# A change to a kernel

A Trainium2 kernel in raw Bass. Each change is traced through the code before it is run; then its result is given, and at the end why.

## The inputs

From the reference program:

~~~python
kernel_name = 'mk_sandwich_d2_jaxref_r8_f634f7'
~~~

The reference program's inputs, by name, type and shape:

~~~text
L0_attn_x: float32 [2, 512, 256]
L0_attn_rms_w: float32 [256]
L0_attn_wq: float32 [256, 256]
L0_attn_bq: float32 [256]
L0_attn_wk: float32 [256, 256]
L0_attn_bk: float32 [256]
L0_attn_wv: float32 [256, 256]
L0_attn_bv: float32 [256]
L0_attn_wo: float32 [256, 256]
L0_attn_bo: float32 [256]
L0_ffn_router_w: float32 [8, 256]
L0_ffn_down_w: float32 [8, 16, 256]
L0_ffn_up_w: float32 [8, 256, 16]
L1_attn_wq: float32 [256, 256]
L1_attn_wk: float32 [256, 256]
L1_attn_wv: float32 [256, 256]
L1_attn_wo: float32 [256, 256]
L1_attn_lq1: float32 [32]
L1_attn_lk1: float32 [32]
L1_attn_lq2: float32 [32]
L1_attn_lk2: float32 [32]
L1_ffn_router_w: float32 [256, 64]
L1_ffn_router_bias: float32 [64]
L1_ffn_wg: float32 [64, 256, 64]
L1_ffn_wu: float32 [64, 256, 64]
L1_ffn_wd: float32 [64, 64, 256]
L1_ffn_swg: float32 [2, 256, 256]
L1_ffn_swu: float32 [2, 256, 256]
L1_ffn_swd: float32 [2, 256, 256]
~~~

## The kernel

This version passes the check below. Parts that the changes do not touch are left out, as marked.

~~~python
from contextlib import ExitStack
import numpy as np
import concourse.bass as bass
from concourse import mybir
P = 128
B, S, D = 2, 512, 256
TOK = B * S
NT = TOK // P
TB = S // P
KT = D // P
HEADS0, HD0 = 16, 16
ROT = HD0 // 2
MAPS = 16
HEADS1, HD1 = 8, 32
HH = HD1 // 2
E0, I0 = 8, 16
E1, F1, TOPK1 = 64, 64, 4
SH, HS = 2, 256
EPS = 1e-5
RMS_EPS1 = 1.1920929e-07
LAMBDA_INIT = 0.2
NEG = -1.0e30
SLOT = (32, 64)
GROUPS = (4, 8)
CHUNKS = ((0,), (1, 3), (2,))
OFF = {0: 0, 1: 0, 3: S - P, 2: 0}
WIDTH = tuple(max(OFF[j] + S - P * j for j in tiles) for tiles in CHUNKS)
NCH = len(CHUNKS)
QSTEPS = 2 * NCH
QUADS = MAPS // 4
PSLOTS = 4
STEPS = QUADS * QSTEPS
WEIGH_AT = (5, 7, 8)
SUM_AT, TAKE_AT = 9, 10
LAST_STEP = STEPS - QSTEPS + TAKE_AT
NORMS = [(0, 0), (0, 1)] + [(k, b) for b in (0, 1) for k in (1, 2, 3, 4)] + \
        [(k, b) for b in (0, 1) for k in (5, 6)] + [(7, 0), (7, 1)]
TURNS = [(0, 0), (0, 1)] + [(k, b) for b in (0, 1) for k in (1, 2)] + [(3, 0), (3, 1)]
MAX_BANKS = 3
TURN_AT = ((9, 3), (17, 2), (25, 1), (26, 0))
MAX_STEPS = 27
def max_beside_ops():
    ops, narrow = [], 0
    for step in range(MAX_STEPS):
        free = 2 - 2 * (step % 2)
        if step < STEPS:
            tile, n = TB - 1 - step // 8, step % 8
            ops += [(step, "max", tile, 4 * (n // 2) + free + a) for a in range(2)]
            if step % 3 == 2:
                ops += [(step, "max", 0, 2 * narrow + a) for a in range(2)]
                narrow += 1
        ops += [(step, "turn", tile, None) for at, tile in TURN_AT if at == step]
    return ops
BESIDE = max_beside_ops()
LAST_HEAD = {tile: max(k for k, op in enumerate(BESIDE) if op[1:3] == ("max", tile)) for tile in range(TB)}
MAX_NO = [sum(op[1] == "max" for op in BESIDE[:k]) for k in range(len(BESIDE))]
TURN_NO = [sum(op[1] == "turn" for op in BESIDE[:k]) for k in range(len(BESIDE))]
# ... lines 58 to 62 left out
SHARED_AT = {OUT1: (0,), OUT1 + TB: (1, 2), ROUTE + 1: (3,)}
AT_ONCE = 3
NSB = SH * HS // P
UP_BANK = (0, 2, 4, 0, 2, 0, 2, 0)
UP_AFTER = {3: 0, 4: 1, 5: 3, 6: 4, 7: 5}
PAIRS = E1 // 2
NTILE = -(-(TOK * TOPK1 + PAIRS * (P - 1)) // P // 8) * 8
U = 8
LAG_GU, LAG_TA, LAG_D = 1, 3, 5
NBODY = NTILE // U
RING = 24
LEAD = 8
OWN = NT
MAGIC = 12582912.0
def opening():
# ... lines 78 to 91 left out
    for i in range(TB):
        for pair in range(HEADS0 // 2):
            yield "pair", HEADS0 // 2 * i + pair
            for at, kind, n in between[i]:
                if at == pair:
                    yield kind, n
    yield "again", TB - 1
def build(nc, x, rms_w, wqkv0, bqkv0, wo0, bo0, wrd0, up0, wqkv1, wo1, lvec, router1, rbias1, wgu1, wd1,
          wsgu, wsd, rope, ident_in, mask_in, before_in, out, h_dram, y_dram):
    f32, f32r, bf16, f16 = mybir.dt.float32, mybir.dt.float32r, mybir.dt.bfloat16, mybir.dt.float16
    u32, i32 = mybir.dt.uint32, mybir.dt.int32
    ALU, ACT, AX = mybir.AluOpType, mybir.ActivationFunctionType, mybir.AxisListType
    ctx = ExitStack()
    with ctx:
        def sb(name, shape, dt=f32):
            return ctx.enter_context(nc.sbuf_tensor(name, shape, dt))
        def at(name, offset, shape, dt):
            return nc.alloc_sbuf_tensor_at(name, shape, dt, offset=offset)
        def sem(name):
            return ctx.enter_context(nc.semaphore(name))
        X = sb("X", [P, NT, D])
        H = sb("H", [P, NT, D])
        XN = sb("XN", [P, NT, D])
        XT = sb("XT", [P, B, KT, S])
        QK = sb("QK", [P, 2, 2 * D])
        RA = sb("RA", [P, 2 * D])
        RB = sb("RB", [P, 2 * D])
# ... lines 119 to 123 left out
        base = nc.lookup_mloc(arena).addr
        QT = at("QT", base, [P, B, 8, S], f32r)
        KTr = at("KTr", base + 4 * 8192, [P, B, 8, S], f32r)
        PR = at("PR", base + 8 * 8192, [P, PSLOTS, 4, S], f32)
        RT = arena[:, 4 * 4096:4 * 4096 + D]
        MASKQ = XN[:, TB:TB + 2, :].rearrange("p t c -> p (t c)")
        MSK = [XN[:, 2 * r:2 * r + 2, :].rearrange("p t c -> p (t c)") for r in range(2)]
        WGU = arena[:, 0:E1 * KT * P]
        WD = arena[:, E1 * KT * P:E1 * KT * P + E1 // 2 * D]
        VA = sb("VA", [P, NT, HEADS0, 32])
        V1 = VA[:, :, :, :].rearrange("p t h c -> p t (h c)")[:, :, 0:D]
        OT = sb("OT", [P, 4, S])
        ones32 = sb("ones32", [P, 32])
        ident = sb("ident", [P, P])
# ... lines 138 to 169 left out
        NA, NB = KP0[:, 0, :], KP0[:, 1, :]
        q0 = QP0[:, :, :, :].rearrange("p b t c -> p (b t c)")
        XG = q0[:, 0:U * D].rearrange("p (r c) -> p r c", r=U)
        XGT = q0[:, U * D:U * D + 4 * D].rearrange("p (r c) -> p r c", r=4)
        Y = q0[:, U * D + 4 * D:U * D + 8 * D].rearrange("p (r c) -> p r c", r=4)
        kf = KP0[:, :, :].rearrange("p r c -> p (r c)")
        A = kf[:, 0:4 * P].rearrange("p (r c) -> p r c", r=4)
        AT = kf[:, 4 * P:8 * P].rearrange("p (r c) -> p r c", r=4)
        SG = RB[:, :].rearrange("p (r c) -> p r c", r=4)
        vf = VA[:, :, :, :].rearrange("p t h c -> p (t h c)")
        halfv = NT * TOPK1 * E1 // 2
        OHB = [vf[:, 2 * b * halfv:(2 * b + 1) * halfv].rearrange("p (t k e) -> p t k e", t=TB, k=TOPK1)
               for b in range(B)]
        PRDB = [vf[:, (2 * b + 1) * halfv:(2 * b + 2) * halfv].rearrange("p (t k e) -> p t k e", t=TB, k=TOPK1)
                for b in range(B)]
        NC = NT * TOPK1
        LO1 = [vf[:, (2 * b + 1) * halfv:(2 * b + 2) * halfv].bitcast(f16).rearrange("p (n c) -> p n c", n=NC // 2)
               for b in range(B)]
        HI1 = wq_sb[:, :, :].rearrange("p k c -> p (k c)").bitcast(f16).rearrange(
            "p (n c) -> p n c", n=NC)
        XGR = [XG[:, r, :] for r in range(U)] + [vf[:, r * D:(r + 1) * D] for r in range(RING - U)]
        wqf = wq_sb[:, :, :].rearrange("p k c -> p (k c)")
        CG = [wqf[:, r * D:(r + 1) * D] for r in range(6)] + [wo_sb[:, r, :] for r in range(KT)] + \
             [XGR[(NTILE - RING + r) % RING] for r in range(RING)]
        WSGU = q0[:, U * D:U * D + 8 * D].rearrange("p (n c) -> p n c", n=NSB)
        WSD = QK[:, :, :].rearrange("p a c -> p (a c)").rearrange("p (n c) -> p n c", n=NSB)
        SACT = [[OT[:, 2 * n + h, :] if n < 2 else
                 XN[:, 4 * h + 2 * (n - 2):4 * h + 2 * (n - 1), :].rearrange("p a c -> p (a c)") for h in range(B)]
                for n in range(NSB)]
        UPART = {u: H[:, 2 * (u - AT_ONCE):2 * (u - AT_ONCE) + 2, :].rearrange("p t c -> p (t c)") if u < 2 * NSB - 1 else RA[:, :]
                 for u in range(AT_ONCE, 2 * NSB)}
        MKF = kf[:, 4 * P:8 * P].rearrange("p (t e) -> p t e", e=E1)
        MK = sb("MK", [P, NT, E1], bf16)
        before = sb("before", [P, P], bf16)
        onesb = sb("onesb", [P, P], bf16)
        ones64 = sb("ones64", [P, E1])
        iota16 = sb("iota16", [P, P], f16)
        iotaf = RA[:, P:2 * P]
        tokid = sb("tokid", [P, NT])
        tile_no = sb("tile_no", [P, 1])
        count2, slots2, upto, past, step2 = (bqkv_sb[:, PAIRS * a:PAIRS * (a + 1)] for a in range(5))
        slot0 = bqkv_sb[:, 5 * PAIRS:7 * PAIRS].rearrange("p (g a) -> p g a", a=2)
        slot8 = sb("slot8", [P, NT, 8])
        hi = sb("hi", [P, NC])
        hi16 = sb("hi16", [P, NC], f16)
        lo16 = sb("lo16", [P, NC], f16)
        wk = sb("wk", [P, NC])
        wsum = sb("wsum", [P, 2 * NT])
# ... lines 218 to 220 left out
        ediag = sb("ediag", [P, P], bf16)
        spare = bqkv_sb[:, 7 * PAIRS:7 * PAIRS + NTILE]
        next_slot = sb("next_slot", [P, 1])
        spread = sb("spread", [P, 1])
        odd = sb("odd", [P, 2, NTILE])
        tmax = sb("tmax", [P, TOPK1])
        unread = sb("unread", [1, TOPK1])
        tlast = sb("tlast", [TOPK1, 1])
        TABS = sb("TABS", [TOPK1, 1], i32)
        nb = sb("nb", [P, NT])
        TABG = sb("TABG", [1, NTILE + 2 * U], i32)
        TABW = sb("TABW", [1, NTILE + 2 * U], i32)
        PSUM = ctx.enter_context(nc.psum_tensor("PSUM", [P, 8, 512], f32))
        def bank(n, k=1):
            return PSUM[:, n:n + k, :].rearrange("p a c -> p (a c)")
# ... lines 236 to 308 left out
        s_tok = sem("s_tok")
        s_idx = sem("s_idx")
        s_hd = [sem(f"s_hd{b}") for b in range(B)]
        s_wgu = sem("s_wgu")
        s_wd = sem("s_wd")
        s_ws = sem("s_ws")
# ... lines 315 to 318 left out
        s_tx = sem("s_tx")
        s_xe = sem("s_xe")
        s_gup = sem("s_gup")
        s_sgs = sem("s_sgs")
        s_a = sem("s_a")
        s_ta = sem("s_ta")
        s_ate = sem("s_ate")
        s_d = sem("s_d")
        s_ye = sem("s_ye")
        s_st = [sem(f"s_st{r}") for r in range(4)]
        s_yq = [sem(f"s_yq{q}") for q in range(3)]
        s_yg = [sem(f"s_yg{c}") for c in range(NT)]
# ... lines 331 to 345 left out
        def slot(l, m):
            if l == 0:
                return m // 4, 32 * (m % 4)
            head, part = m // 2, m % 2
            return 2 * (head // 2) + part, 64 * (head % 2)
        def tunits(l):
            return [(a, 4 * n) for a in (0, 1) for n in range(GROUPS[l] // 4)]
        MUNITS = [(i, n) for i in range(TB) for n in range(HEADS0)]
        def max_ops(step):
            return [(k, kind, tile, head) for k, (at, kind, tile, head) in enumerate(BESIDE) if at == step]
        def max_bank(k):
            return bank(5 + k % MAX_BANKS)
        def weigh_bank(b, q):
            return bank(4 + q % 2 if b else 4)
        def turn_bank(c, n):
            return bank(6 + n)
        def project_banks0(c):
            return (2, 3) if c == 1 else (4, 5)
        def norm_no(k, b):
            return NORMS.index((k, b)) + 1
        def turn_no(k, b):
            return TURNS.index((k, b)) + 1
        def map_of(l, n):
            q, c = n // 4, n % 4
            return n if l == 0 else 2 * (4 * (q // 2) + c) + q % 2
        def high_parts(sc, did, settle, qp, kp, rq, rk, d):
            did(sc.activation(qp[:, :, 0:d].bitcast(f32r), rq, ACT.Copy))
            did(sc.activation(kp[:, :, 0:d].bitcast(f32r), rk, ACT.Copy))
            did(sc.activation(qp[:, :, d:2 * d].bitcast(f32r), rq, ACT.Copy))
            did(sc.activation(kp[:, :, 2 * d:3 * d].bitcast(f32r), rk, ACT.Copy), s_hi)
        def high_parts1(sc, did, qp, kp, rq, rk, d):
            did(sc.activation(qp[:, :, 0:d].bitcast(f32r), rq, ACT.Copy))
            did(sc.activation(kp[:, :, 0:d].bitcast(f32r), rk, ACT.Copy), s_hi)
        def more_high_parts1(dv, did, qp, kp, rq, rk, d):
            did(dv.tensor_copy(qp[:, :, d:2 * d].bitcast(f32r), rq))
            did(dv.tensor_copy(kp[:, :, 2 * d:3 * d].bitcast(f32r), rk), s_hi2)
        def low_parts(pool, qp, kp, rq, rk, d):
            pool.tensor_tensor(qp[:, :, 2 * d:3 * d], rq, qp[:, :, 0:d], ALU.subtract)
            pool.tensor_tensor(kp[:, :, d:2 * d], rk, kp[:, :, 0:d], ALU.subtract).then_inc(s_pad, 1)
        def parts0(c):
            qp = QP0[:, c // TB, c % TB, :].rearrange("p (h c) -> p h c", c=32)
            kp = KP0[:, c % 2, :].rearrange("p (h c) -> p h c", c=32)
            ra = QK[:, 1, c % 2 * D:(c % 2 + 1) * D].rearrange("p (h f) -> p h f", f=ROT)
            return qp, kp, ra[:, 0:16, :], ra[:, 16:32, :], ROT
        def parts1(c):
            qp = QKP1[:, c % 2, 1, :].rearrange("p (h c) -> p h c", c=64)
            kp = QKP1[:, c % 2, 0, :].rearrange("p (h c) -> p h c", c=64)
            q16 = QK[:, c % 2, :].rearrange("p (m d) -> p m d", d=HH)
            return qp, kp, q16[:, 0:16, :], q16[:, 16:32, :], HH
        def at_step(step):
            q, r = divmod(step, QSTEPS)
            return q, r // 2, r % 2
        def weighs_at(step):
            for r, chunk in zip(WEIGH_AT, range(NCH)):
                q, rest = divmod(step - r, QSTEPS)
                if not rest and 0 <= q < QUADS:
                    return q, chunk
            return None
        def quad_at(step, at):
            q, rest = divmod(step - at, QSTEPS)
            return q if not rest and 0 <= q < QUADS else None
        def weighed(at, q):
            return NCH * (QUADS * at + q + 1)
        @block.sync
        def _(sp):
            sp.dma_start(X[:, 0:TB, :], x[0:S, :].rearrange("(t p) d -> p t d", p=P)).then_inc(s_x0, 16)
            sp.dma_start(ident[:, :], ident_in).then_inc(s_id, 16)
            sp.dma_start(X[:, TB:NT, :], x[S:TOK, :].rearrange("(t p) d -> p t d", p=P)).then_inc(s_x, 16)
            sp.dma_start(rms_sb[:, :], rms_w).then_inc(s_wc, 16)
# ... lines 415 to 440 left out
            for n in range(4):
                e = slice(8 * n, 8 * (n + 1))
                sp.dma_start(WGU[:, n * 4096:(n + 1) * 4096].rearrange("p (e c) -> p e c", e=8),
                             wgu1[e, :, :].rearrange("e p c -> p e c")).then_inc(s_wgu, 16)
            sp.wait_ge(s_xn, turn_no(3, 1))
            sp.dma_start(h_dram[S:TOK, :].rearrange("(t p) d -> p t d", p=P), XN[:, TB:NT, :]).then_inc(s_hd[1], 16)
# ... lines 447 to 449 left out
            def store(i, m, row):
                sp.wait_ge(s_ye, i + 1)
                sp.dma_start(row, Y[:, m % 4, :]).then_inc(s_st[m % 4], 16)
            y_rows = y_dram.rearrange("(j m p) d -> j m p d", m=U, p=P)
            with sp.Fori(0, NBODY) as j:
                for m in range(U):
                    store(U * j + m, m, y_rows[bass.ds(j, 1), m].rearrange("a p d -> (a p) d"))
            for r in range(4):
                sp.wait_ge(s_st[r], 16 * NTILE // 4)
            for c in range(NT):
                sp.wait_ge(s_tfin, c + 1)
# ... lines 461 to 463 left out
        def _(pool):
# ... lines 465 to 471 left out
            pool.memset(KP0[:, :, :].rearrange("p r (h c) -> p r h c", c=32)[:, :, :, 3 * ROT:3 * ROT + 2], 1.0).then_inc(s_pool, 1)
            pool.iota(iota_f[:, :], [[1, E1]], base=0, channel_multiplier=0,
                      allow_small_or_imprecise_dtypes=True)
            pool.iota(iotaf[:, :], [[1, P]], base=1, channel_multiplier=0,
                      allow_small_or_imprecise_dtypes=True)
            pool.iota(tokid[:, :], [[P, NT]], base=-TOK, channel_multiplier=1,
                      allow_small_or_imprecise_dtypes=True)
            pool.iota(spread[:, :], [[1, 1]], base=-TOK, channel_multiplier=TOK // P,
                      allow_small_or_imprecise_dtypes=True)
            pool.iota(next_slot[:, :], [[1, 1]], base=1, channel_multiplier=P,
                      allow_small_or_imprecise_dtypes=True)
            pool.iota(tile_no[:, :], [[1, 1]], base=0, channel_multiplier=1,
                      allow_small_or_imprecise_dtypes=True).then_inc(s_pool, 1)
            for c in range(NT):
                pool.wait_ge(s_hi, c + 1)
                low_parts(pool, *parts0(c))
            def keep_past(l, b, step):
                at = 2 * l + b
                q, chunk, half = at_step(step)
                tiles = PR[:, (NCH * (QUADS * at + q) + chunk) % PSLOTS, 2 * half:2 * half + 2, :]
                pool.wait_ge(s_p, at * STEPS + step + 1)
                for j in CHUNKS[chunk]:
                    diag = tiles[:, :, OFF[j]:OFF[j] + P]
                    ins = pool.affine_select(diag, diag, [[0, 2], [1, P]], ALU.is_ge, 0.0, base=0, channel_multiplier=-1)
                ins.then_inc(s_mk, 1)
            def after0(b, step):
                i = step - PREP - 2
                if 0 <= i < TB:
                    c = b * TB + i
                    pool.wait_ge(s_hi, NT + c + 1)
                    low_parts(pool, *parts1(c))
            def attend(l, b, beside, steps):
                for step in range(max(STEPS, steps)):
                    if step < STEPS:
                        keep_past(l, b, step)
                    if step < steps:
                        beside(step)
# ... lines 509 to 512 left out
            for b in range(B):
                pool.wait_ge(s_hd[b], 16)
            pool.wait_ge(s_idx, 1)
            for i in range(NTILE):
                if i == U:
# ... lines 518 to 524 left out
            for j in range(NC):
                k, c = TOPK1 - 1 - j // NT, j % NT
                if c == 0:
                    _, stored = nc.values_load_multi_w_load_instructions(
                        TABS[k:k + 1, 0:1], engines=[mybir.EngineType.Pool], min_val=16, max_val=16 * NTILE // 4)
                    for r in range(4):
                        pool.wait_ge(s_st[r], stored[0])
                    pool.tensor_tensor(unread[:, k:k + 1], unread[:, k:k + 1], unread[:, k:k + 1], ALU.add)
                if j < OWN:
# ... lines 534 to 541 left out
        def _(pe):
            def turn_tokens(k, b, first):
                pe.wait_ge(s_xn, turn_no(k, b))
                for kt in range(KT):
                    for i in range(TB):
                        mm = pe.transpose(bank(first + kt)[:, i * P:(i + 1) * P],
                                          XN[:, b * TB + i, kt * P:(kt + 1) * P], ident[:, :])
                mm.then_inc(s_xtps, 1)
            def project_qk(b, i, qk):
                for kt in range(KT):
                    pe.matmul(qk, XT[:, b, kt, i * P:(i + 1) * P], wq_sb[:, kt, 0:2 * D],
                              start=(kt == 0), stop=(kt == KT - 1))
            def project_v(b, i, v):
                for kt in range(KT):
                    mm = pe.matmul(v[:, 0:D], XT[:, b, kt, i * P:(i + 1) * P],
                                   wq_sb[:, kt, 2 * D:3 * D], start=(kt == 0), stop=(kt == KT - 1))
                mm.then_inc(s_qkv, 1)
# ... lines 559 to 571 left out
            def maxima(b, i, n, o):
                g, row = slot(0, n)
                nk = (i + 1) * P
                pe.matmul(o[:, 0:nk], QT[row:row + 32, b, g, i * P:(i + 1) * P], KTr[row:row + 32, b, g, 0:nk],
                          start=True, stop=True).then_inc(s_mps, 1)
            def turn_again(b, i, o, no):
                pe.wait_ge(s_neg, b * TB + no + 1)
                for g in range(4):
                    mm = pe.transpose(o[:, g * P:(g + 1) * P], QP0[:, b, i, g * P:(g + 1) * P], ident[:, :])
                mm.then_inc(s_rqps, 1)
            def weigh(l, b, q, chunk):
# ... lines 583 to 585 left out
                if c and chunk == 0:
                    pe.wait_ge(s_pve, c if l or c <= QUADS else c - 1)
                for j in CHUNKS[chunk]:
                    for ones in range(1 + l):
# ... lines 590 to 601 left out
            def scores(l, b, step):
                c = (2 * l + b) * STEPS + step
                if c >= 2:
                    pe.wait_ge(s_p, c - 1)
                q, chunk, half = at_step(step)
                for j in CHUNKS[chunk]:
                    for k in (2 * half, 2 * half + 1):
                        g, row = slot(l, map_of(l, 4 * q + k))
                        mm = pe.matmul(bank(k)[:, OFF[j]:OFF[j] + S - j * P], KTr[row:row + SLOT[l], b, g, j * P:(j + 1) * P],
                                       QT[row:row + SLOT[l], b, g, j * P:S], start=True, stop=True)
                mm.then_inc(s_sc, 1)
            def attend(l, b, beside, steps):
                for step in range(max(LAST_STEP + 1, steps)):
                    if step < STEPS:
                        scores(l, b, step)
                    if beside is max_beside and step < steps:
                        beside(step)
                    if weighs_at(step):
                        weigh(l, b, *weighs_at(step))
                    if beside is not max_beside and step < steps:
                        beside(step)
            def max_beside(step):
                for k, kind, tile, head in max_ops(step):
                    if k >= MAX_BANKS:
                        if BESIDE[k - MAX_BANKS][1] == "max":
                            pe.wait_ge(s_mrd, len(MUNITS) + MAX_NO[k - MAX_BANKS] + 1)
                        else:
                            pe.wait_ge(s_rq, TB + TURN_NO[k - MAX_BANKS] + 1)
                    if kind == "max":
                        maxima(1, tile, head, max_bank(k))
                    else:
                        turn_again(1, tile, max_bank(k), TURN_NO[k])
# ... lines 634 to 734 left out
            def shared_down(c):
                for n in range(NSB):
                    mm = pe.matmul(bank(c // 2)[:, c % 2 * D:(c % 2 + 1) * D],
                                   SACT[n][c // TB][:, c % TB * P:(c % TB + 1) * P], WSD[:, n, :],
                                   start=(n == 0), stop=(n == NSB - 1))
                mm.then_inc(s_sd, 1)
# ... lines 741 to 831 left out
            for n in range(NC):
                if n == 8:
                    pe.wait_ge(s_tmax, 1)
                    pe.transpose(bank(7)[0:TOPK1, 2 * P:3 * P], tmax[:, :], ident[:, :]).then_inc(s_tmps, 1)
                if n == 16:
                    pe.wait_ge(s_ediag, 1)
                    pe.matmul(bank(7)[:, P:2 * P], onesb[:, :], ediag[:, :], start=True, stop=True).then_inc(s_eps, 1)
                if n % (2 * TOPK1) == 0:
                    pe.wait_ge(s_lo1, n // (2 * TOPK1) + 1)
# ... lines 841 to 843 left out
            mm.then_inc(s_tok, 1)
            def columns(tab, top, i):
                _, v = nc.values_load_multi_w_load_instructions(
                    tab[0:1, i:i + 4], engines=[mybir.EngineType.PE], min_val=0, max_val=top,
                    skip_runtime_bounds_check_because="the pair is at most 31")
                return v
            ups, downs = {}, {}
            def fetch_up(i):
                if i < NTILE + LAG_GU:
                    ups[i // 4] = columns(TABG, (PAIRS - 1) * KT * 2 * P, i)
            def fetch_down(i):
                if i < NTILE + LAG_D:
                    downs[i // 4] = columns(TABW, (PAIRS - 1) * D, i)
            def step(i):
                if i < NTILE:
                    pe.wait_ge(s_gx[i % RING], 16 * (i // RING + 1))
                    if i >= 2:
                        pe.wait_ge(s_xe, i - 1)
                    for kt in range(KT):
                        mm = pe.transpose(bank(i % 2)[:, kt * P:(kt + 1) * P], XGR[i % RING][:, kt * P:(kt + 1) * P], ident[:, :])
                    mm.then_inc(s_tx, 1)
                if i % 4 == 1:
                    fetch_down(i + 3)
                if 0 <= i - LAG_D:
                    t, r = i - LAG_D, (i - LAG_D) % 4
                    pe.wait_ge(s_ate, t + 1)
                    if t >= 2:
                        pe.wait_ge(s_ye, t - 1)
                    pe.matmul(bank(6 + r % 2)[:, 0:D], AT[:, r, :], WD[:, bass.ds(downs[i // 4][i % 4], D)],
                              start=True, stop=True).then_inc(s_d, 1)
                if i % 4 == 2:
                    fetch_up(i + 2)
                if 0 <= i - LAG_GU < NTILE:
                    t, r = i - LAG_GU, (i - LAG_GU) % 4
                    pe.wait_ge(s_xe, t + 1)
                    if t >= 2:
                        pe.wait_ge(s_a, t - 1)
                    for kt in range(KT):
                        mm = pe.matmul(bank(2 + r % 2)[:, 0:2 * P], XGT[:, r, kt * P:(kt + 1) * P],
                                       WGU[:, bass.ds(ups[i // 4][i % 4] + kt * 2 * P, 2 * P)], start=(kt == 0), stop=(kt == KT - 1))
                    mm.then_inc(s_gup, 1)
                if 0 <= i - LAG_TA < NTILE:
                    t, r = i - LAG_TA, (i - LAG_TA) % 4
                    pe.wait_ge(s_a, t + 1)
                    if t >= 2:
                        pe.wait_ge(s_ate, t - 1)
                    pe.transpose(bank(4 + r % 2)[:, 0:P], A[:, r, :], ident[:, :]).then_inc(s_ta, 1)
            pe.wait_ge(s_wgu, 64)
            pe.wait_ge(s_wd, 32)
            pe.wait_ge(s_idx, 1)
            pe.wait_ge(s_sg, 2 * NSB)
            fetch_up(0)
            for i in range(NTILE + LAG_D):
                step(i)
            pe.wait_ge(s_gt, 2 * NSB)
# ... lines 899 to 901 left out
        def _(sc):
            last = [None, 0]
            counts = {}
            def did(ins, s=None):
                s = s or s_ac
                ins.then_inc(s, 1)
                counts[id(s)] = counts.get(id(s), 0) + 1
                last[:] = [s, counts[id(s)]]
            def settle():
                sc.wait_ge(last[0], last[1])
            def root(src, dst, bias, s):
                did(sc.activation(dst, src, ACT.Ln, bias=bias, scale=1.0))
                settle()
                did(sc.activation(dst, dst, ACT.Exp, scale=-0.5), s)
            def rstd_of(k, b):
                sc.wait_ge(s_var, norm_no(k, b))
                t = slice(b * TB, (b + 1) * TB)
                root(mv[:, t, 1], rstd[:, t], eps_sb[:, 0:1], s_rstd)
            def store_xt(k, b, first):
                sc.wait_ge(s_xtps, turn_no(k, b))
                for kt in range(KT):
                    ins = sc.activation(XT[:, b, kt, :], bank(first + kt), ACT.Copy,
                                        scale=rms_sb[:, kt:kt + 1] if k == 0 else 1.0)
                    did(ins, s_xt if kt == KT - 1 else None)
            def store_padded(b, i, u, q, g0, o):
                sc.wait_ge(s_tps, u + 1)
                dst = (QT if q else KTr)[:, b, g0:g0 + 4, i * P:(i + 1) * P]
                did(sc.activation(dst, o.rearrange("p (g c) -> p g c", g=4), ACT.Copy), s_tev)
            def store_again(b, i, o, no):
                sc.wait_ge(s_rqps, b * TB + no + 1)
                did(sc.activation(QT[:, b, 0:4, i * P:(i + 1) * P], o.rearrange("p (g c) -> p g c", g=4), ACT.Copy), s_rq)
# ... lines 933 to 948 left out
            def sums(l, b, q):
                if l:
                    n = b * 4 + q
                    sc.wait_ge(s_pv, weighed(2 + b, q))
                    if n:
                        sc.wait_ge(s_pve, 8 + n)
                    did(sc.activation(NA, bank(5), ACT.Ln))
                    settle()
                    did(sc.activation(NA, NA, ACT.Exp, scale=-1.0), s_na)
            def max_beside(step):
                for k, kind, tile, head in max_ops(step):
                    if kind == "turn":
                        store_again(1, tile, max_bank(k), TURN_NO[k])
# ... lines 962 to 1008 left out
            def shared_silu(u):
                sc.wait_ge(s_gu, u + 1)
                if u % NSB == 2:
                    sc.wait_ge(s_hd[u // NSB], 16)
                if u < AT_ONCE:
                    did(sc.activation(SACT[u % NSB][u // NSB], bank(UP_BANK[u]), ACT.Silu), s_sg)
                else:
                    did(sc.activation(SACT[u % NSB][u // NSB], bank(UP_BANK[u]), ACT.Silu))
                    did(sc.activation(UPART[u], bank(UP_BANK[u] + 1), ACT.Copy), s_sg)
            def routed_exp(b):
                sc.wait_ge(s_rte, b + 1)
                did(sc.activation(exl[:, :, :], shl[:, :, :], ACT.Exp), s_rex)
# ... lines 1021 to 1066 left out
            def name_tokens(g):
                sc.wait_ge(s_hi1, g + 1)
                for c in (2 * g, 2 * g + 1):
                    ones = HI1[:, TOPK1 * c:TOPK1 * (c + 1), 0:NTILE]
                    did(sc.activation(ones, ones, ACT.Copy, scale=tokid[:, c:c + 1]), s_named)
            for u in range(AT_ONCE, 2 * NSB):
                shared_silu(u)
# ... lines 1074 to 1078 left out
            name_tokens(3)
            routed_exp(1)
            sc.preload_act_table_set("silu_and_others")
            def step(i, m):
                fixed = isinstance(i, int)
                def wait(s, value):
                    if not fixed or value > 0:
                        sc.wait_ge(s, value)
                if not fixed or i < NTILE:
                    sc.wait_ge(s_tx, i + 1)
                    wait(s_gup, i - 3)
                    sc.activation(XGT[:, m % 4, :], bank(m % 2)[:, 0:D], ACT.Copy).then_inc(s_xe, 1)
                if not fixed or i >= 1:
                    r = (m - 1) % 4
                    sc.wait_ge(s_gup, i)
                    wait(s_a, i - 4)
                    sc.activation(SG[:, r, :], bank(2 + r % 2)[:, 0:2 * F1], ACT.Silu).then_inc(s_sgs, 1)
            for m in range(U):
                step(m, m)
            with sc.Fori(1, NBODY) as j:
                for m in range(U):
                    step(U * j + m, m)
            step(NTILE, 0)
            sc.preload_act_table_set("natural_log_exp_and_others")
            for g in range(NT // 2):
                t = slice(2 * g, 2 * g + 2)
                sc.wait_ge(s_tvar, g + 1)
                root(mv[:, t, 1], rstd[:, t], eps_sb[:, 0:1], s_trstd)
                if g < NT // 2 - 1:
                    settle()
                    for c in (2 * g, 2 * g + 1):
                        did(sc.activation(nb[:, c:c + 1], mv[:, c, 0:1], ACT.Copy, scale=rstd[:, c:c + 1]))
                    for c in (2 * g, 2 * g + 1):
                        did(sc.activation(H[:, c, :], H[:, c, :], ACT.Copy, scale=rstd[:, c:c + 1]), s_hn if c % 2 else None)
        @block.vector
        def _(dv):
            last = [None, 0]
            counts = {}
            def did(ins, s=None):
                s = s or s_dv
                ins.then_inc(s, 1)
                counts[id(s)] = counts.get(id(s), 0) + 1
                last[:] = [s, counts[id(s)]]
            def settle():
                dv.wait_ge(last[0], last[1])
            def stats(k, b, src):
                for i in range(TB):
                    did(dv.bn_stats(st[:, b * TB + i, :], src[:, b * TB + i, :]))
                settle()
                for i in range(TB):
                    t = b * TB + i
                    did(dv.bn_aggr(mv[:, t, :], st[:, t, :]), s_var if i == TB - 1 else None)
            def normalise(k, b, src, dst, s=None):
                dv.wait_ge(s_rstd, norm_no(k, b))
                for i in range(TB):
                    t = b * TB + i
                    did(dv.tensor_scalar(dst[:, t, :], src[:, t, :], mv[:, t, 0:1], rstd[:, t:t + 1],
                                         ALU.subtract, ALU.mult), s if i == TB - 1 else None)
            def add_norm(k, b):
                normalise(k, b, H, H)
                settle()
                t = slice(b * TB, (b + 1) * TB)
                did(dv.tensor_tensor(X[:, t, :], X[:, t, :], H[:, t, :], ALU.add))
                settle()
            def bc(ap, n):
                return ap.unsqueeze(1).broadcast_to([P, n, ap.shape[-1]])
# ... lines 1145 to 1165 left out
            did(dv.memset(ones64[:, :], 1.0))
            did(dv.memset(TABG[:, :], 0))
            did(dv.memset(idxf[:, :, :], -1.0))
            did(dv.memset(TABW[:, :], 0))
# ... lines 1170 to 1177 left out
            did(dv.tensor_reduce(lam_sb[:, 0:2], lv_sb[:, 0:4:2, :], AX.X, ALU.add), s_lamd)
            dv.wait_ge(s_pool, 2)
            did(dv.tensor_copy(iota16[:, :], iotaf[:, :]))
            did(dv.tensor_copy(before[:, :], RA[:, 0:P]), s_const)
            dv.wait_ge(s_pool, 1)
            dv.wait_ge(s_wc, 64)
            def prepare0(b, i):
# ... lines 1185 to 1200 left out
            def maxima(b, m, i, n, o, last_head):
                nk, c = (i + 1) * P, b * TB + i
                dv.wait_ge(s_mps, b * len(MUNITS) + m + 1)
                if b or m >= 2:
                    dv.wait_ge(s_mrd, b * len(MUNITS) + m - 1)
                did(dv.tensor_tensor_reduce(MSK[m % 2][:, 0:nk], o[:, 0:nk], MASKQ[:, S - nk:S], op0=ALU.add, op1=ALU.max,
# ... lines 1207 to 1255 left out
            def attend(l, b, beside, steps):
                for step in range(max(LAST_STEP + 1, steps)):
                    take_at = TAKE_AT if l or b else SUM_AT
                    if quad_at(step, take_at) is not None:
                        evacuate(l, b, quad_at(step, take_at))
                    if step < steps:
                        beside(step)
            def max_beside(step):
                for k, kind, tile, head in max_ops(step):
                    if kind == "max":
                        maxima(1, MAX_NO[k], tile, head, max_bank(k), k == LAST_HEAD[tile])
# ... lines 1267 to 1356 left out
            def weights(b):
                did(dv.tensor_tensor(PRDB[b], OHB[b], exl[:, :, :].unsqueeze(2).broadcast_to([P, TB, TOPK1, E1]), ALU.mult))
                settle()
                did(dv.tensor_reduce(wk[:, b * TB * TOPK1:(b + 1) * TB * TOPK1].rearrange("p (t k) -> p t k", k=TOPK1),
                                     PRDB[b], AX.X, ALU.add))
            def shared_gate(u):
                sact = SACT[u % NSB][u // NSB]
                dv.wait_ge(s_sg, u + 1)
                did(dv.tensor_tensor(sact, sact, bank(UP_BANK[u] + 1) if u < AT_ONCE else UPART[u], ALU.mult), s_gt)
# ... lines 1366 to 1464 left out
            for g in range(NC // G1):
# ... lines 1466 to 1473 left out
                if g == 1:
                    settle()
                    did(dv.tensor_scalar(ecol[:, 3:4], ecol[:, 1:2], slot0[:, 0, 1:2], next_slot[:, 0:1], ALU.add, ALU.subtract))
                    did(dv.tensor_scalar(ediag[:, 0:NTILE], ident[:, 0:NTILE], ecol[:, 2:3], None, ALU.mult))
                did(dv.tensor_tensor(LO1[g // 2][:, half, :], iota16[:, :].unsqueeze(1).broadcast_to([P, G1, P]),
                                     lo16[:, n].unsqueeze(2).broadcast_to([P, G1, P]), ALU.is_equal), s_lo1)
                if g == 0:
                    did(dv.tensor_reduce(tmax[:, :], hi16[:, :].rearrange("p (t k) -> p k t", k=TOPK1), AX.X, ALU.max), s_tmax)
                    settle()
                    did(dv.tensor_reduce(ecol[:, 1:2], step2, AX.X, ALU.add))
                    did(dv.tensor_scalar(ecol[:, 2:3], ecol[:, 0:1], float(PAIRS - 1), None, ALU.min))
                if g == 1:
                    settle()
                    did(dv.tensor_scalar(ecol[:, 3:4], ecol[:, 3:4], 0.0, float(P), ALU.max, ALU.min))
                    settle()
                    did(dv.tensor_scalar(ediag[:, NTILE:2 * NTILE], ident[:, 0:NTILE], ecol[:, 3:4], None, ALU.mult), s_ediag)
            dv.wait_ge(s_eps, 1)
            pair_row, even_row = bank(7)[:, P:P + NTILE], bank(7)[:, P + NTILE:P + 2 * NTILE]
            did(dv.tensor_scalar(TABG[:, LAG_GU:LAG_GU + NTILE], pair_row[0:1, :], float(KT * 2 * P), None, ALU.mult))
            did(dv.tensor_scalar(TABW[:, LAG_D:LAG_D + NTILE], pair_row[0:1, :], float(D), None, ALU.mult))
            did(dv.tensor_scalar(odd[:, 0, :], even_row, tile_no[:, 0:1], None, ALU.is_gt))
            did(dv.tensor_scalar(odd[:, 1, :], even_row, tile_no[:, 0:1], None, ALU.is_le))
            did(dv.tensor_scalar(slotu[:, :].rearrange("p (t k) -> p t k", k=TOPK1), slot4, -1.0, None, ALU.add))
            dv.wait_ge(s_tok, 1)
            did(dv.tensor_scalar(spare[:, :], bank(5)[:, 0:NTILE], 0.0, spread[:, 0:1], ALU.is_equal, ALU.mult))
            settle()
            did(dv.scalar_tensor_tensor(out=tok_of[:, :], in0=bank(5)[:, 0:NTILE], scalar=float(TOK), in1=spare[:, :],
                                        op0=ALU.add, op1=ALU.add), s_idx)
            dv.wait_ge(s_tmps, 1)
            did(dv.tensor_reduce(tlast[:, :], bank(7)[0:TOPK1, 2 * P:3 * P], AX.X, ALU.max))
# ... lines 1504 to 1514 left out
            def step(i, m):
                fixed = isinstance(i, int)
                def has(lag):
                    return not fixed or 0 <= i - lag < NTILE
                def wait(s, value):
                    if not fixed or value > 0:
                        dv.wait_ge(s, value)
                if has(LAG_D):
                    t, r = i - LAG_D, (m - LAG_D) % 4
                    dv.wait_ge(s_d, t + 1)
                    if m:
                        wait(s_st[r], 4 * (i - m) + 16 * ((m - LAG_D) // 4))
                    if m == U - 1:
                        wait(s_st[(U - LAG_D) % 4], 4 * (i - m) + 16 * ((U - LAG_D) // 4))
                    dv.tensor_copy(Y[:, r, :], bank(6 + r % 2)[:, 0:D]).then_inc(s_ye, 1)
                if has(LAG_TA):
                    t, r = i - LAG_TA, (m - LAG_TA) % 4
                    dv.wait_ge(s_ta, t + 1)
                    wait(s_d, t - 3)
                    dv.tensor_copy(AT[:, r, :], bank(4 + r % 2)[:, 0:P]).then_inc(s_ate, 1)
                if has(LAG_GU):
                    t, r = i - LAG_GU, (m - LAG_GU) % 4
                    dv.wait_ge(s_sgs, t + 1)
                    wait(s_ta, t - 3)
                    for half in range(2):
                        par = odd[:, half, t:t + 1] if fixed else odd[:, half, bass.ds(t, 1)]
                        ins = dv.scalar_tensor_tensor(out=A[:, r, half * F1:(half + 1) * F1], in0=SG[:, r, half * F1:(half + 1) * F1], scalar=par,
                                                      in1=bank(2 + r % 2)[:, (2 + half) * F1:(3 + half) * F1], op0=ALU.mult, op1=ALU.mult)
                    ins.then_inc(s_a, 1)
            for m in range(U):
                step(m, m)
            did(dv.tensor_scalar(tlast[:, :], tlast[:, :], 1.5, 0.25, ALU.add, ALU.mult))
# ... lines 1547 to 1549 left out
            did(dv.tensor_scalar(TABS[:, :], tlast[:, :], -MAGIC, 16.0, ALU.add, ALU.mult), s_last)
            with dv.Fori(1, NBODY) as j:
                for m in range(U):
                    step(U * j + m, m)
            for m in range(LAG_D):
                step(NTILE + m, m)
            for q in range(TOPK1 - 1):
# ... lines 1557 to 1570 left out
            def finish(g):
                dv.wait_ge(s_hn, g + 1)
                for c in (2 * g, 2 * g + 1):
                    did(dv.scalar_tensor_tensor(out=X[:, c, :], in0=H[:, c, :], scalar=nb[:, c:c + 1], in1=X[:, c, :],
                                                op0=ALU.subtract, op1=ALU.add), s_tfin)
# ... lines 1576 to 1596 left out
_ORDER = ["x", "rms_w", "wqkv0", "bqkv0", "wo0", "bo0", "wrd0", "up0", "wqkv1", "wo1", "lvec", "router1", "rbias1",
# ... lines 1598 to 1614 left out
    def slots(w):
        return w.reshape(D, HEADS1 // 2, 2, 2, HH).transpose(0, 1, 3, 2, 4).reshape(D, D)
    def experts(w):
        return w.reshape(PAIRS, 2, KT, P, F1).transpose(0, 3, 2, 1, 4)
    def shared(w):
        return w.reshape(SH, KT, P, HS // P, P).transpose(0, 3, 2, 1, 4).reshape(NSB, P, KT * P)
# ... lines 1621 to 1637 left out
def kernel(**inputs):
    import concourse.bacc as bacc
    from concourse.bass_utils import run_bass_kernel_spmd
    arrays = {**layouts({k: np.asarray(v) for k, v in inputs.items()}), **constants()}
    nc = bacc.Bacc("TRN2", target_bir_lowering=False, num_devices=1)
    aps = [nc.dram_tensor(f"in_{n}", arrays[n].shape, mybir.dt.float32, kind="ExternalInput").ap() for n in _ORDER]
    out = nc.dram_tensor("out_x", (TOK, D), mybir.dt.float32, kind="ExternalOutput").ap()
    h_dram = nc.dram_tensor("tokens", (TOK, D), mybir.dt.float32).ap()
    y_dram = nc.dram_tensor("expert_outputs", (NTILE * P, D), mybir.dt.float32).ap()
    build(nc, *aps, out, h_dram, y_dram)
    r = run_bass_kernel_spmd(nc, [{f"in_{n}": arrays[n] for n in _ORDER}], core_ids=[0])
    return r.results[0]["out_x"].reshape(B, S, D)
~~~

## The check

Each version is built for the chip and then run in the instruction-level simulator with its race detector on. The run must end, and the outputs must be finite and agree with the reference within bounds. A version can fail by a data race, a semaphore race, a deadlock, NaN or inf, wrong values, a read of memory that it has not written, or a refusal by the build. The simulator fills memory that was never written with NaN and refuses most reads of bytes that still belong to an earlier tile.

## Change 1, to the kernel above

~~~diff
--- before.py
+++ after.py
@@ -68,7 +68,7 @@
 PAIRS = E1 // 2
 NTILE = -(-(TOK * TOPK1 + PAIRS * (P - 1)) // P // 8) * 8
 U = 8
-LAG_GU, LAG_TA, LAG_D = 1, 3, 5
+LAG_GU, LAG_D = 1, 3
 NBODY = NTILE // U
 RING = 24
 LEAD = 8
@@ -173,8 +173,9 @@
         XGT = q0[:, U * D:U * D + 4 * D].rearrange("p (r c) -> p r c", r=4)
         Y = q0[:, U * D + 4 * D:U * D + 8 * D].rearrange("p (r c) -> p r c", r=4)
         kf = KP0[:, :, :].rearrange("p r c -> p (r c)")
-        A = kf[:, 0:4 * P].rearrange("p (r c) -> p r c", r=4)
-        AT = kf[:, 4 * P:8 * P].rearrange("p (r c) -> p r c", r=4)
+        UPT = kf[:, 4 * P:8 * P].rearrange("p (r c) -> p r c", r=4)
+        AT = kf[:, 0:4 * P].rearrange("p (r c) -> p r c", r=4)
+        WB = XT[:, :, :, :].rearrange("p b k s -> p (b k s)").rearrange("p (r c) -> p r c", r=4)
         SG = RB[:, :].rearrange("p (r c) -> p r c", r=4)
         vf = VA[:, :, :, :].rearrange("p t h c -> p (t h c)")
         halfv = NT * TOPK1 * E1 // 2
@@ -206,7 +207,7 @@
         iota16 = sb("iota16", [P, P], f16)
         iotaf = RA[:, P:2 * P]
         tokid = sb("tokid", [P, NT])
-        tile_no = sb("tile_no", [P, 1])
+        place = sb("place", [P, P], f16)
         count2, slots2, upto, past, step2 = (bqkv_sb[:, PAIRS * a:PAIRS * (a + 1)] for a in range(5))
         slot0 = bqkv_sb[:, 5 * PAIRS:7 * PAIRS].rearrange("p (g a) -> p g a", a=2)
         slot8 = sb("slot8", [P, NT, 8])
@@ -222,7 +223,7 @@
         spare = bqkv_sb[:, 7 * PAIRS:7 * PAIRS + NTILE]
         next_slot = sb("next_slot", [P, 1])
         spread = sb("spread", [P, 1])
-        odd = sb("odd", [P, 2, NTILE])
+        bound = sb("bound", [P, NTILE])
         tmax = sb("tmax", [P, TOPK1])
         unread = sb("unread", [1, TOPK1])
         tlast = sb("tlast", [TOPK1, 1])
@@ -321,8 +322,8 @@
         s_gup = sem("s_gup")
         s_sgs = sem("s_sgs")
         s_a = sem("s_a")
-        s_ta = sem("s_ta")
-        s_ate = sem("s_ate")
+        s_wb = sem("s_wb")
+        s_upt = sem("s_upt")
         s_d = sem("s_d")
         s_ye = sem("s_ye")
         s_st = [sem(f"s_st{r}") for r in range(4)]
@@ -479,8 +480,6 @@
             pool.iota(spread[:, :], [[1, 1]], base=-TOK, channel_multiplier=TOK // P,
                       allow_small_or_imprecise_dtypes=True)
             pool.iota(next_slot[:, :], [[1, 1]], base=1, channel_multiplier=P,
-                      allow_small_or_imprecise_dtypes=True)
-            pool.iota(tile_no[:, :], [[1, 1]], base=0, channel_multiplier=1,
                       allow_small_or_imprecise_dtypes=True).then_inc(s_pool, 1)
             for c in range(NT):
                 pool.wait_ge(s_hi, c + 1)
@@ -847,10 +846,7 @@
                     tab[0:1, i:i + 4], engines=[mybir.EngineType.PE], min_val=0, max_val=top,
                     skip_runtime_bounds_check_because="the pair is at most 31")
                 return v
-            ups, downs = {}, {}
-            def fetch_up(i):
-                if i < NTILE + LAG_GU:
-                    ups[i // 4] = columns(TABG, (PAIRS - 1) * KT * 2 * P, i)
+            downs = {}
             def fetch_down(i):
                 if i < NTILE + LAG_D:
                     downs[i // 4] = columns(TABW, (PAIRS - 1) * D, i)
@@ -866,33 +862,28 @@
                     fetch_down(i + 3)
                 if 0 <= i - LAG_D:
                     t, r = i - LAG_D, (i - LAG_D) % 4
-                    pe.wait_ge(s_ate, t + 1)
+                    pe.wait_ge(s_a, t + 1)
                     if t >= 2:
                         pe.wait_ge(s_ye, t - 1)
                     pe.matmul(bank(6 + r % 2)[:, 0:D], AT[:, r, :], WD[:, bass.ds(downs[i // 4][i % 4], D)],
                               start=True, stop=True).then_inc(s_d, 1)
-                if i % 4 == 2:
-                    fetch_up(i + 2)
                 if 0 <= i - LAG_GU < NTILE:
                     t, r = i - LAG_GU, (i - LAG_GU) % 4
                     pe.wait_ge(s_xe, t + 1)
-                    if t >= 2:
-                        pe.wait_ge(s_a, t - 1)
-                    for kt in range(KT):
-                        mm = pe.matmul(bank(2 + r % 2)[:, 0:2 * P], XGT[:, r, kt * P:(kt + 1) * P],
-                                       WGU[:, bass.ds(ups[i // 4][i % 4] + kt * 2 * P, 2 * P)], start=(kt == 0), stop=(kt == KT - 1))
+                    pe.wait_ge(s_wb, t + 1)
+                    if t >= 4:
+                        pe.wait_ge(s_sgs, t - 3)
+                        pe.wait_ge(s_upt, t - 3)
+                    for part in range(2):
+                        for kt in range(KT):
+                            w0 = (2 * kt + part) * P
+                            mm = pe.matmul(bank(2 + r)[:, part * P:(part + 1) * P], WB[:, r, w0:w0 + P],
+                                           XGT[:, r, kt * P:(kt + 1) * P], start=(kt == 0), stop=(kt == KT - 1))
                     mm.then_inc(s_gup, 1)
-                if 0 <= i - LAG_TA < NTILE:
-                    t, r = i - LAG_TA, (i - LAG_TA) % 4
-                    pe.wait_ge(s_a, t + 1)
-                    if t >= 2:
-                        pe.wait_ge(s_ate, t - 1)
-                    pe.transpose(bank(4 + r % 2)[:, 0:P], A[:, r, :], ident[:, :]).then_inc(s_ta, 1)
-            pe.wait_ge(s_wgu, 64)
             pe.wait_ge(s_wd, 32)
             pe.wait_ge(s_idx, 1)
             pe.wait_ge(s_sg, 2 * NSB)
-            fetch_up(0)
+            fetch_down(0)
             for i in range(NTILE + LAG_D):
                 step(i)
             pe.wait_ge(s_gt, 2 * NSB)
@@ -1079,26 +1070,39 @@
             name_tokens(3)
             routed_exp(1)
             sc.preload_act_table_set("silu_and_others")
-            def step(i, m):
-                fixed = isinstance(i, int)
-                def wait(s, value):
-                    if not fixed or value > 0:
-                        sc.wait_ge(s, value)
-                if not fixed or i < NTILE:
+            ups = {}
+            def fetch_up(t):
+                if t < NTILE:
+                    _, ups[t // 4] = nc.values_load_multi_w_load_instructions(
+                        TABG[0:1, t:t + 4], engines=[mybir.EngineType.Activation], min_val=0, max_val=(PAIRS - 1) * KT * 2 * P,
+                        skip_runtime_bounds_check_because="the pair is at most 31")
+            def take_weights(t):
+                if t < NTILE:
+                    if t >= 4:
+                        sc.wait_ge(s_gup, t - 3)
+                    sc.activation(WB[:, t % 4, :], WGU[:, bass.ds(ups[t // 4][t % 4], KT * 2 * P)], ACT.Copy).then_inc(s_wb, 1)
+                    if t % 4 == 1:
+                        fetch_up(t + 3)
+            def step(i):
+                if i < NTILE:
                     sc.wait_ge(s_tx, i + 1)
-                    wait(s_gup, i - 3)
-                    sc.activation(XGT[:, m % 4, :], bank(m % 2)[:, 0:D], ACT.Copy).then_inc(s_xe, 1)
-                if not fixed or i >= 1:
-                    r = (m - 1) % 4
-                    sc.wait_ge(s_gup, i)
-                    wait(s_a, i - 4)
-                    sc.activation(SG[:, r, :], bank(2 + r % 2)[:, 0:2 * F1], ACT.Silu).then_inc(s_sgs, 1)
-            for m in range(U):
-                step(m, m)
-            with sc.Fori(1, NBODY) as j:
-                for m in range(U):
-                    step(U * j + m, m)
-            step(NTILE, 0)
+                    if i >= 4:
+                        sc.wait_ge(s_gup, i - 3)
+                    sc.activation(XGT[:, i % 4, :], bank(i % 2)[:, 0:D], ACT.Copy).then_inc(s_xe, 1)
+                take_weights(i + 2)
+                if i >= 1:
+                    t = i - 1
+                    sc.wait_ge(s_gup, t + 1)
+                    if t >= 4:
+                        sc.wait_ge(s_a, t - 3)
+                    sc.activation(SG[:, t % 4, :], bank(2 + t % 4)[:, 0:P], ACT.Silu).then_inc(s_sgs, 1)
+            sc.wait_ge(s_wgu, 64)
+            sc.wait_ge(s_idx, 1)
+            fetch_up(0)
+            take_weights(0)
+            take_weights(1)
+            for i in range(NTILE + 1):
+                step(i)
             sc.preload_act_table_set("natural_log_exp_and_others")
             for g in range(NT // 2):
                 t = slice(2 * g, 2 * g + 2)
@@ -1178,6 +1182,8 @@
             did(dv.tensor_reduce(lam_sb[:, 0:2], lv_sb[:, 0:4:2, :], AX.X, ALU.add), s_lamd)
             dv.wait_ge(s_pool, 2)
             did(dv.tensor_copy(iota16[:, :], iotaf[:, :]))
+            did(dv.tensor_copy(place[0:F1, :], iotaf[0:F1, :]))
+            did(dv.tensor_scalar(place[F1:2 * F1, :], iotaf[F1:2 * F1, :], -1.0, None, ALU.mult))
             did(dv.tensor_copy(before[:, :], RA[:, 0:P]), s_const)
             dv.wait_ge(s_pool, 1)
             dv.wait_ge(s_wc, 64)
@@ -1489,10 +1495,10 @@
                     did(dv.tensor_scalar(ediag[:, NTILE:2 * NTILE], ident[:, 0:NTILE], ecol[:, 3:4], None, ALU.mult), s_ediag)
             dv.wait_ge(s_eps, 1)
             pair_row, even_row = bank(7)[:, P:P + NTILE], bank(7)[:, P + NTILE:P + 2 * NTILE]
-            did(dv.tensor_scalar(TABG[:, LAG_GU:LAG_GU + NTILE], pair_row[0:1, :], float(KT * 2 * P), None, ALU.mult))
+            did(dv.tensor_scalar(TABG[:, 0:NTILE], pair_row[0:1, :], float(KT * 2 * P), None, ALU.mult))
             did(dv.tensor_scalar(TABW[:, LAG_D:LAG_D + NTILE], pair_row[0:1, :], float(D), None, ALU.mult))
-            did(dv.tensor_scalar(odd[:, 0, :], even_row, tile_no[:, 0:1], None, ALU.is_gt))
-            did(dv.tensor_scalar(odd[:, 1, :], even_row, tile_no[:, 0:1], None, ALU.is_le))
+            did(dv.tensor_scalar(bound[0:F1, :], even_row[0:F1, :], 0.5, None, ALU.add))
+            did(dv.tensor_scalar(bound[F1:2 * F1, :], even_row[F1:2 * F1, :], -1.0, None, ALU.mult))
             did(dv.tensor_scalar(slotu[:, :].rearrange("p (t k) -> p t k", k=TOPK1), slot4, -1.0, None, ALU.add))
             dv.wait_ge(s_tok, 1)
             did(dv.tensor_scalar(spare[:, :], bank(5)[:, 0:NTILE], 0.0, spread[:, 0:1], ALU.is_equal, ALU.mult))
@@ -1522,25 +1528,19 @@
                 if has(LAG_D):
                     t, r = i - LAG_D, (m - LAG_D) % 4
                     dv.wait_ge(s_d, t + 1)
-                    if m:
-                        wait(s_st[r], 4 * (i - m) + 16 * ((m - LAG_D) // 4))
-                    if m == U - 1:
-                        wait(s_st[(U - LAG_D) % 4], 4 * (i - m) + 16 * ((U - LAG_D) // 4))
+                    wait(s_st[r], 4 * (i - m) + 16 * ((m - LAG_D) // 4))
                     dv.tensor_copy(Y[:, r, :], bank(6 + r % 2)[:, 0:D]).then_inc(s_ye, 1)
-                if has(LAG_TA):
-                    t, r = i - LAG_TA, (m - LAG_TA) % 4
-                    dv.wait_ge(s_ta, t + 1)
-                    wait(s_d, t - 3)
-                    dv.tensor_copy(AT[:, r, :], bank(4 + r % 2)[:, 0:P]).then_inc(s_ate, 1)
                 if has(LAG_GU):
                     t, r = i - LAG_GU, (m - LAG_GU) % 4
+                    edge = bound[:, t:t + 1] if fixed else bound[:, bass.ds(t, 1)]
+                    dv.wait_ge(s_gup, t + 1)
+                    wait(s_a, t - 3)
+                    dv.scalar_tensor_tensor(out=UPT[:, r, :], in0=place[:, :], scalar=edge, in1=bank(2 + r)[:, P:2 * P],
+                                            op0=ALU.is_lt, op1=ALU.mult).then_inc(s_upt, 1)
                     dv.wait_ge(s_sgs, t + 1)
-                    wait(s_ta, t - 3)
-                    for half in range(2):
-                        par = odd[:, half, t:t + 1] if fixed else odd[:, half, bass.ds(t, 1)]
-                        ins = dv.scalar_tensor_tensor(out=A[:, r, half * F1:(half + 1) * F1], in0=SG[:, r, half * F1:(half + 1) * F1], scalar=par,
-                                                      in1=bank(2 + r % 2)[:, (2 + half) * F1:(3 + half) * F1], op0=ALU.mult, op1=ALU.mult)
-                    ins.then_inc(s_a, 1)
+                    dv.wait_ge(s_upt, t + 1)
+                    wait(s_d, t - 3)
+                    dv.tensor_tensor(AT[:, r, :], UPT[:, r, :], SG[:, r, :], ALU.mult).then_inc(s_a, 1)
             for m in range(U):
                 step(m, m)
             did(dv.tensor_scalar(tlast[:, :], tlast[:, :], 1.5, 0.25, ALU.add, ALU.mult))
~~~

### Trace

1. Hunks in order.
 - Constants: `LAG_TA` goes and `LAG_D` becomes 3.
 - Views: `A` goes; `UPT` = kf[4P:8P], `AT` = kf[0:4P], `WB` = XT as 4 slots of 512 columns.
 - Tensors: `tile_no` gives way to `place` (f16 [P,P]), `odd` to `bound` ([P,NTILE]).
 - Semaphores: `s_ta`, `s_ate` give way to `s_wb`, `s_upt`.
 - Pool: the second `s_pool` increment moves to the `next_slot` iota.
 - PE: down waits `s_a`; up uses WB as stationary and XGT as moving into banks 2..5; `fetch_up`, the transpose and the `s_wgu` wait go; `fetch_down(0)` is added.
 - ACT: `fetch_up` and `take_weights` are added, and the loop is unrolled.
 - DVE: `place`, `bound`, TABG offset 0, the Y wait, and UPT then AT.

2. Sizes. NTILE: 4096 + 32·127 = 8160, over 128 and rounded up gives 64, so NBODY = 8. XT has 2·2·512 = 2048 columns, which equals 4·512 for WB. `odd` took 512 bytes per partition; `bound` and `place` take 256 each. There is no growth to speak of.

3. Arithmetic of the turned product. One pair holds KT·2·P = 512 columns; the old matmul read kt·256 to kt·256+256, gate in the first 128 and up in the next. The new `w0 = (2 * kt + part) * P` gives 0 and 256 for gate, 128 and 384 for up. The output has the 2·F1 weight columns on partitions and 128 tokens along the free dimension, which is what the old transpose left in AT. The down matmul `AT[:, r, :]` against WD is unchanged in meaning.

4. Mask. `iotaf` has base 1, so column j holds j+1. Lower half: j+1 < even+0.5 means j < even, the same as old `even_row is_gt tile_no`. Upper half: -(j+1) < -even means j >= even, the same as old `is_le`. Values up to 128 are exact in f16. `place` is made after `dv.wait_ge(s_pool, 2)`, beside the `iota16` read of the same bytes and before `s_const`, so RA still holds the iota. `bound` precedes a `settle()` and the loop.

5. Tables. TABG is written at 0:64 before `s_idx`, and ACT waits `s_idx` before `fetch_up(0)`. At t=1 it fetches 4..7, at t=5 it fetches 8..11, and at t=61 `fetch_up(64)` does nothing. The largest start is 31·512 = 15872, plus 512 = 16384, the width of WGU; `sc.wait_ge(s_wgu, 64)` has moved with the read. TABW is written at 3:67. The first use is i=3 with downs[0], from the added `fetch_down(0)`; the last is i=66, from the fetch of 64..67, where index 67 still holds the memset zero. No read is unwritten.

6. Could WB overwrite XT while PE still reads it for router or shared work? `shared_up` is left out. ACT's first WB write follows its `s_idx` wait; `s_idx` follows DVE's `s_tok` wait, and `s_tok` is on a PE matmul after the earlier PE work. The Trainium skill's TensorE page says matmuls complete in program order, so those reads are finished. A further alias of XT in left-out lines cannot be seen.

7. Slot reuse at t=8, r=0. ACT refills WB[0] and XGT[0] after `s_gup >= 5`, that is, tile 4 done. PE writes bank 2 after `s_sgs >= 5` and `s_upt >= 5`, so both readers of tile 4 are finished. DVE overwrites UPT[0] after `s_a >= 5` and AT[0] after `s_d >= 5`. ACT overwrites SG[0] after `s_a >= 5`. Each threshold names exactly tile 4. DVE also waits `s_upt >= 9` before AT reads UPT, covering its own engine's read-after-write.

8. First use of banks 2..5. PE waits `s_idx` and `s_sg >= 2 * NSB`, so ACT's shared reads and DVE's bank 5 token read precede. Bank 7 still holds `tlast`'s source after `s_idx`, but the first write there is the down matmul of t=1 after `s_a >= 2`, and DVE reaches that after the `tlast` reduce. The two groups in one bank (part 0, then part 1) run one after the other, so the second start clears no unfinished sum.

9. Does the chain cycle?
 - First trips: ACT takes WB 0 and 1 after `s_idx`. PE i=0 transposes; ACT copies XGT0; PE i=1 does up 0; DVE step 1 makes UPT0, ACT step 1 makes SG0, then AT0. PE i=3 needs `s_a >= 1`, already given.
 - Middle, i=20: PE transposes 20, down 17 needs `s_a >= 18` from DVE step 18, up 19 needs WB 19 from ACT step 17. ACT step 20 needs `s_gup >= 19` for WB 22, given at PE step 19.
 - Last: ACT step 64 makes SG 63, DVE step 64 makes AT 63, PE step 66 does down 63.
 Every wait points backwards.

10. Y and stores. The DVE wait is `4 * (i - m) + 16 * ((m - LAG_D) // 4)`. With i = 8j+m it is 32j + 16·floor((m-3)/4), equal to 16·floor(t/4). At i=8, t=5: 32-16 = 16, one earlier store in slot 1. At i=7, t=4: 16. In the tail, i=64, t=61: 240 = 16·15. Each slot has its own semaphore, and the next store waits for `s_ye`, so no two stores share a count in flight.

11. Tail banks. `shared_down` writes banks 0..3. PE has waited `s_a` to 64, and each AT follows `s_sgs` and UPT, so banks 2..5 have been fully read.

12. Do ACT and DVE meet in one bank? ACT: `sc.wait_ge(s_gup, t + 1)`, then Silu of `bank(2 + t % 4)[:, 0:P]`. DVE: `dv.wait_ge(s_gup, t + 1)`, then reads `bank(2 + r)[:, P:2 * P]`. Nothing orders the two; the old DVE read came after `s_sgs`. The Trainium skill's PSUM page warns that ScalarE and VectorE reads of one bank and quadrant at once raise PSUM_COLLISION on silicon, even at disjoint columns. So this is a true hazard of the chip. For the check the columns are disjoint and both accesses are reads, so no value in the simulator depends on their order; whether its detector counts such a pair is not shown.

13. Operand rules. The `scalar_tensor_tensor` has one PSUM input, an SBUF f16 input and an f32 [P,1] scalar; the AT product has two SBUF inputs from partition 0. ACT's copy from WGU is SBUF to SBUF with a register offset. Slices at partitions 0 and 64 start on quadrants. Nothing here is refused by a stated rule.

14. Weighing. Values, tables, counts and slot reuse agree. The new access to XT closes on `sc.wait_ge(s_idx, 1)`. The one remaining risk is step 12, a read beside a read in one bank, which would give a bank conflict if the detector counts it. The forecast is a pass, with B as the alternative.

Verdict before the run: it passes the check (chance of passing: 66 in 100).

### Result

The version failed with a data race.

~~~text
PsumBankConflict: PSUM bank conflict (core 0): Activation READ(PSUM) and the earlier DVE READ(PSUM) both use PSUM bank 2, partitions 0-31, and nothing orders them: the earlier instruction is DVE instruction #770 and engine Activation is only synchronized with DVE instructions through #758.
Prior Instruction I-7089 : DVE TensorScalarPtr wait:S[s_gup]>=1 out=[dt.float32@KP0_set+512:[[1024, 128], [1, 128]]] in=[dt.float16@place_set:[[128, 128], [1, 128]], dt.float32@bound_set:[[64, 128], [1, 1]], dt.float32@PSUM_set+1152:[[4096, 128], [1, 128]]] op0=AluOpType.is_lt reverse0=False op1=AluOpType.mult reverse1=False apply_transpose=False is_tensor_scalar_addr=False is_scalar_tensor_tensor=True is_tensor_tensor_scan=False negate_second_output=False  update:S[s_upt]++1
Current Instruction I-4974 : ACT Activation wait:S[s_gup]>=1 out=[dt.float32@RB_set:[[512, 128], [1, 128]]] in=[dt.float32@PSUM_set+1024:[[4096, 128], [1, 128]], 0, 1, 0] func=ActivationFunctionType.Silu  update:S[s_sgs]++1
~~~

## Trying a fix

Step 12 found it. DVE #770 reads PSUM at +1152, tile 0's up half; Activation's Silu reads +1024, its gate half. Both are in bank 2 and wait only on `s_gup`. Taking DVE's existing `s_sgs` wait before its read orders all four banks.

~~~diff
--- before.py
+++ after.py
@@ -1535,8 +1535,8 @@
                     edge = bound[:, t:t + 1] if fixed else bound[:, bass.ds(t, 1)]
                     dv.wait_ge(s_gup, t + 1)
+                    dv.wait_ge(s_sgs, t + 1)
                     wait(s_a, t - 3)
                     dv.scalar_tensor_tensor(out=UPT[:, r, :], in0=place[:, :], scalar=edge, in1=bank(2 + r)[:, P:2 * P],
                                             op0=ALU.is_lt, op1=ALU.mult).then_inc(s_upt, 1)
-                    dv.wait_ge(s_sgs, t + 1)
                     dv.wait_ge(s_upt, t + 1)
                     wait(s_d, t - 3)
~~~

Each DVE read of banks 2 to 5 now follows the Silu of its own tile. Activation reads that bank again only after PE has waited for `s_upt` and raised `s_gup`, so the reverse order also holds. Silu t needs only `s_gup` and `s_a` of tile t-4, so no cycle forms. No count or space changes. The remaining risk is a later fault in the loop or its tail, beyond where this run stopped. Chance of passing: 85 in 100.

The patched version passed the check.

The pass confirms that the order cures the conflict; the patched version was not run on a chip. The patch gives up the overlap of DVE's up read with the same tile's Silu, and makes DVE's `s_gup` wait redundant. The forecast's "needs only" is too narrow: Activation first waits `s_tx`, and PE raises `s_gup` for t after a down product that waits `s_a` of tile t-2. Both still point backwards.

## Why change 1 failed

By the PSUM page of the Trainium skill, a ScalarE read and a VectorE read need an order between them when they share a bank and quadrant; disjoint columns do not free them of it. Before the change, DVE's `dv.wait_ge(s_sgs, t + 1)` stood ahead of its PSUM read and supplied that order.

A run on a chip would go wrong if the reads overlapped: the same page reports such a pair raising `PSUM_COLLISION` and returning wrong data. Not run on a chip here.

The trace in hindsight. Step 12 found the exact pair and then set it aside: "both accesses are reads, so no value in the simulator depends on their order". It left open whether the detector counts two reads, although it had just cited the page that counts them as a collision. Step 14 therefore forecast a pass with the fault in hand.

Step 8 checked the first use of the banks against earlier users, step 7 their reuse by a later tile, and step 11 the tail. The two readers of one tile were weighed in step 12 alone, where the missing order should have decided the forecast.

The runs showed no second fault: the patched version keeps the four slots and the counts of step 7, and it passed.

To carry over. When a change lets ScalarE and VectorE both start on one matmul semaphore, check that their PSUM operands lie in different banks (or quadrants) or that one waits for the other; disjoint columns and read-only access do not help.
